# A change to a kernel

A Trainium2 kernel in Tile for eight cores. Each change is traced through the code before it is run; then its result is given, and at the end why.

## The inputs

From the reference program:

~~~python
kernel_name = 'mk_seq_postln_d1_jaxref_r4_d491ce'
~~~

The reference program's inputs, by name, type and shape, before any split over the cores:

~~~text
L0_attn_x: bfloat16 [2, 2048, 256]
L0_attn_Wq_w: bfloat16 [256, 256]
L0_attn_Wq_b: bfloat16 [256]
L0_attn_Wk_w: bfloat16 [256, 256]
L0_attn_Wk_b: bfloat16 [256]
L0_attn_Wv_w: bfloat16 [256, 256]
L0_attn_Wv_b: bfloat16 [256]
L0_attn_convq_w: bfloat16 [256, 256, 3]
L0_attn_convq_b: bfloat16 [256]
L0_attn_convk_w: bfloat16 [256, 256, 3]
L0_attn_convk_b: bfloat16 [256]
L0_attn_qproj_w: bfloat16 [256, 512]
L0_attn_qproj_b: bfloat16 [256]
L0_attn_kproj_w: bfloat16 [256, 512]
L0_attn_kproj_b: bfloat16 [256]
L0_attn_tau1_w: bfloat16 [512, 1, 3]
L0_attn_tau1_b: bfloat16 [512]
L0_attn_tau2_w: bfloat16 [16, 512, 1]
L0_attn_tau2_b: bfloat16 [16]
L0_attn_del1_w: bfloat16 [512, 1, 3]
L0_attn_del1_b: bfloat16 [512]
L0_attn_del2_w: bfloat16 [16, 512, 1]
L0_attn_del2_b: bfloat16 [16]
L0_attn_out_w: bfloat16 [256, 256]
L0_attn_out_b: bfloat16 [256]
L0_ffn_weight: bfloat16 [256, 256]
L0_ffn_bias: bfloat16 [256]
L0_ffn_delta_w: bfloat16 [256, 8]
L0_ffn_delta_act: bfloat16 [1]
~~~

## The kernel

This version passes the check below. Parts that the changes do not touch are left out, as marked.

~~~python
from concourse import mybir
import concourse.bass as bass
f32 = mybir.dt.float32
bf16 = mybir.dt.bfloat16
i32 = mybir.dt.int32
ACT = mybir.ActivationFunctionType
ALU = mybir.AluOpType
AX = mybir.AxisListType
L, D = 2048, 256
GROUPS = [list(range(8))]
UQ = 256
NU = 16
# ... lines 13 to 23 left out
def kernel(tc, ins, outs):
    nc = tc.nc
    I = {k.replace("L0_attn_", "").replace("L0_ffn_", "f_"): v for k, v in ins.items()}
    out = outs[0]
    x = I["x"]
    pid = nc.partition_id()
    a_ = nc.snap(pid // 4)
    g_ = nc.snap(pid % 4)
    dr = nc.dram_tensor("gates", [8, 32, 512], bf16)
    with tc.tile_pool(name="sb", bufs=1) as sb, tc.tile_pool(
        name="wk", bufs=2
    ) as wk, tc.tile_pool(name="ps", bufs=1, space=bass.MemoryType.PSUM) as ps:
        def psA(shape, dt=f32):
            return ps.tile(shape, dt, name="psA", tag="A", bufs=2)
        def psB(shape, dt=f32):
# ... lines 39 to 54 stand in the diff
        nc.scalar.dma_start(out=P_sb[64:128, :], in_=I["kproj_w"][:, :])
        nc.scalar.dma_start(out=P_sb[0:64, :], in_=I["qproj_w"][:, :])
        for n, e in (("k", nc.sync), ("q", nc.scalar)):
            C_sb[n] = sb.tile([128, 2, 768], bf16, name="C_" + n)
            e.dma_start(
                out=C_sb[n][:], in_=I["conv%s_w" % n].rearrange("(oc p) i j -> p oc (i j)", p=128)
            )
        for n in ("k", "q"):
            W_sb[n] = sb.tile([128, 2, 256], bf16, name="W_" + n)
            nc.sync.dma_start(
                out=W_sb[n][:], in_=I["W%s_w" % n].rearrange("(ic p) c -> p ic c", p=128)
            )
        ident = sb.tile([128, 128], bf16, name="ident")
        zero = sb.tile([128, 512], bf16, name="zero")
        nc.vector.memset(zero[:], 0.0)
        nc.vector.memset(ident[:], 1.0)
        nc.gpsimd.affine_select(
            out=ident[:], in_=ident[:], compare_op=ALU.is_equal, fill=0.0, base=0,
            pattern=[[-1, 128]], channel_multiplier=1,
        )
        b1 = sb.tile([128, 8], bf16, name="b1")
        for k, n in enumerate(("tau1_b", "del1_b")):
            nc.gpsimd.dma_start(
                out=b1[:, 4 * k : 4 * k + 4].rearrange("p (cc par) -> p cc par", cc=2),
                in_=I[n].rearrange("(cc p par) -> p cc par", cc=2, p=128),
            )
        Wt2 = sb.tile([32, 512], bf16, name="Wt2")
        nc.gpsimd.dma_start(out=Wt2[0:16, :], in_=I["tau2_w"].rearrange("h c one -> h (c one)"))
        nc.gpsimd.dma_start(out=Wt2[16:32, :], in_=I["del2_w"].rearrange("h c one -> h (c one)"))
        b2 = sb.tile([32, 1], bf16, name="b2")
        nc.gpsimd.dma_start(out=b2[0:16, :], in_=I["tau2_b"].rearrange("(h one) -> h one", one=1))
        nc.gpsimd.dma_start(out=b2[16:32, :], in_=I["del2_b"].rearrange("(h one) -> h one", one=1))
        bqk = {}
        for n, e in (("k", nc.gpsimd), ("q", nc.sync)):
            t = sb.tile([128, 2, 2], bf16, name="bb_" + n)
            e.dma_start(out=t[:, 0, :], in_=I["W%s_b" % n].rearrange("(ic p) -> p ic", p=128))
            e.dma_start(out=t[:, 1, :], in_=I["conv%s_b" % n].rearrange("(ic p) -> p ic", p=128))
            pb = sb.tile([128, 1], bf16, name="pb_" + n)
            for half in range(2):
                e.dma_start(
                    out=pb[64 * half : 64 * half + 64, :],
                    in_=I["%sproj_b" % n].rearrange("(h one) -> h one", one=1),
                )
            bqk[n] = (t, pb)
        Wv_sb = sb.tile([64, 256], bf16, name="Wv_sb")
        nc.sync.dma_start(out=Wv_sb[:], in_=I["Wv_w"][:, :])
        ow_sb = sb.tile([128, 2, 256], bf16, name="ow_sb")
        fw_sb = sb.tile([128, 2, 256], bf16, name="fw_sb")
        dw_sb = sb.tile([128, 2, 8], bf16, name="dw_sb")
# ... lines 104 to 110 stand in the diff
            nc.sync.dma_start(out=fw_sb[:], in_=I["f_weight"].rearrange("(oc p) c -> p oc c", p=128))
            nc.sync.dma_start(out=dw_sb[:], in_=I["f_delta_w"].rearrange("(oc p) c -> p oc c", p=128))
            nc.sync.dma_start(
                out=da_sb[:], in_=I["f_delta_act"].rearrange("(a b) -> a b", a=1).to_broadcast([128, 1])
            )
            nc.sync.dma_start(
                out=ob_sb[:], in_=I["out_b"].rearrange("(a b) -> a b", a=1).to_broadcast([128, 256])
            )
# ... lines 119 to 125 stand in the diff
                    "one p qb c -> (one p) qb c"
                ),
            )
# ... lines 129 to 136 stand in the diff
            QX = sb.tile([128, 2, 2048], bf16, name="QX")
            KX = sb.tile([128, 2, 2048], bf16, name="KX")
            scl = sb.tile([32, 1], f32, name="scl")
            nc.vector.memset(scl[:], 0.5)
            nc.vector.memset(scl[0:16, :], 0.125)
            W2T = sb.tile([128, 8, 32], bf16, name="W2T")
            nc.vector.memset(W2T[:], 0.0)
            cb = {n: sb.tile([128, 1], f32, name="cb_" + n) for n in "qk"}
            for n in "qk":
                nc.vector.memset(cb[n][:], 0.0)
            for b in (32, 96):
                nc.vector.memset(cb["q"][b : b + 16], 1.0)
                nc.vector.memset(cb["q"][b : b + 1], 0.0)
# ... lines 150 to 159 stand in the diff
                for n in range(4):
                    for cc in range(2):
                        nc.tensor.transpose(
                            pt[:, cc, 128 * n : 128 * n + 128],
                            x_sb[:, 4 * g4 + n, 128 * cc : 128 * cc + 128],
# ... lines 165 to 171 stand in the diff
            xo = sb.tile([128, 2, 514], bf16, name="xo")
            nc.vector.tensor_copy(xo[:], xT[:, :, bass.ds(g_ * 512 + 1, 514)])
            b1f = sb.tile([128, 8], f32, name="b1f")
            nc.vector.tensor_copy(b1f[:], b1[:])
            b2h = sb.tile([32, 1], f32, name="b2h")
# ... lines 177 to 194 stand in the diff
                nc.tensor.transpose(
                    pt[:, i, :], Wt2[:, cc * 256 + par : cc * 256 + 256 : 2], ident[0:32, 0:32]
                )
            nc.vector.tensor_copy(W2T[:, 0:4, 0:16], pt[:, :, 0:16])
            nc.vector.tensor_copy(W2T[:, 4:8, 16:32], pt[:, :, 16:32])
            PT = sb.tile([128, 4, 128], bf16, name="PT")
# ... lines 201 to 207 stand in the diff
                pb_ = psB([128, 2, 3, 64])
                for qk, n in enumerate(("q", "k")):
                    hs = slice(64 * qk, 64 * qk + 64)
                    for j in range(3):
                        for oc in range(2):
                            nc.tensor.matmul(
                                pb_[:, qk, j, :],
                                lhsT=C_sb[n][:, oc, ic * 384 + j : ic * 384 + 384 : 3],
                                rhs=PT[:, 2 + oc, hs],
                                start=(oc == 0), stop=(oc == 1 and j != 1),
                            )
                        if j == 1:
                            nc.tensor.matmul(
                                pb_[:, qk, j, :], lhsT=ident[:], rhs=PT[:, ic, hs], start=False, stop=True
                            )
                nc.vector.tensor_copy(Bh[:, ic], pb_[:])
                nc.vector.tensor_tensor(Bl[:, ic], pb_[:], Bh[:, ic], op=ALU.subtract)
            Ah = sb.tile([128, 2, 2, 3, 64], bf16, name="Ah")
            Al = sb.tile([128, 2, 2, 3, 64], bf16, name="Al")
            def foldA(cc):
                pa_ = psB([128, 2, 192])
                for qk, n in enumerate(("q", "k")):
                    k = 0
                    for ic in range(2):
                        for bt in (Bh, Bl):
                            nc.tensor.matmul(
                                pa_[:, qk, :], lhsT=W_sb[n][:, ic, 128 * cc : 128 * cc + 128],
                                rhs=bt[:, ic, qk].rearrange("p j h -> p (j h)"),
                                start=(k == 0), stop=(k == 3),
                            )
                            k += 1
                nc.vector.tensor_copy(Ah[:, cc].rearrange("p a j h -> p a (j h)"), pa_[:])
                nc.vector.tensor_tensor(
# ... lines 241 to 257 stand in the diff
            nc.vector.tensor_scalar(td[:], tg[:], scl[:], scl[:], op0=ALU.mult, op1=ALU.add)
            with tc.collective(replica_groups=GROUPS, shared_outs=[dr[:]], sems=1) as cc_:
                (recv,) = cc_.sems
                inc = cc_.remote_dma_broadcast_einops(dr[:], td[:], remote_sem=recv, repeat="R p f -> S R p f")
                cc_.wait_inc(recv, inc, acquire=[dr[:]])
            tb = sb.tile([128, 2, 512], bf16, name="tb")
# ... lines 264 to 274 stand in the diff
                    ident[:].rearrange("q (ap hh d) -> q ap hh d", hh=2, d=16),
                )
            btot, bed = {}, {}
            def biases(n):
# ... lines 279 to 298 stand in the diff
                nc.vector.tensor_copy(bc[:, 0:4], pbz[:])
                nc.vector.tensor_copy(bc[:, 4:5], pbias[:])
                tot = sb.tile([128, 1], f32, name="btot_" + n)
                nc.vector.tensor_reduce(tot[:], bc[:], axis=AX.X, op=ALU.add)
                btot[n], bed[n] = tot, bc
# ... lines 304 to 314 stand in the diff
                                t0 = 512 * (2 * pair + half) + j + 1
                                nc.tensor.matmul(
                                    pp[64 * half : 64 * half + 64, :], lhsT=at[:, cc, qk, j, :],
                                    rhs=xT[:, cc, t0 : t0 + 512], start=(k == 0), stop=(k == 11),
                                )
                            k += 1
                return pp
            def edge(n, pair, pp):
                if pair == 0:
                    nc.vector.tensor_tensor(pp[0:64, 0:1], pp[0:64, 0:1], bed[n][0:64, 0:1], op=ALU.subtract)
                else:
                    nc.vector.tensor_tensor(
                        pp[64:128, 511:512], pp[64:128, 511:512], bed[n][64:128, 2:3], op=ALU.subtract
                    )
            def kpieces(pair, pp):
                edge("k", pair, pp)
                nc.scalar.activation(hi["k"][:, pair], pp[:], ACT.Identity, bias=btot["k"][:])
# ... lines 332 to 351 stand in the diff
                e.tensor_tensor(qf[:, pair, cs], qp[:, pair, cs], tb[:, pair, cs], op=ALU.mult)
                nc.scalar.copy(hi["q"][:, pair, cs], qf[:, pair, cs])
                e.tensor_tensor(lo["q"][:, pair, cs], qf[:, pair, cs], hi["q"][:, pair, cs], op=ALU.subtract)
            def qrep(pair, ch):
                cs = slice(256 * ch, 256 * ch + 256)
                for p in range(2):
                    pq = psB([128, 2, 256])
                    for half in range(2):
                        for m, t in enumerate((hi, lo)):
                            nc.tensor.matmul(
                                pq[:, half], lhsT=sel[:, m, half, p, :], rhs=t["q"][:, pair, cs],
                                start=(m == 0), stop=(m == 1),
                            )
                    dst = QX[:, p, 1024 * pair : 1024 * pair + 1024].rearrange("q (a b) -> q a b", a=2)[:, :, cs]
                    nc.scalar.activation(dst, pq[:], ACT.Identity, bias=cb["q"][:])
# ... lines 367 to 388 stand in the diff
                nc.gpsimd.memset(t[:], 0.0)
            VX = sb.tile([128, 16, 4, 32], bf16, name="VX")
            nc.gpsimd.memset(VX[:], 1.0)
# ... lines 392 to 401 stand in the diff
                    nc.tensor.transpose(pt[:, cc, :], Wv_sb[:, 128 * cc : 128 * cc + 128], ident[0:64, 0:64])
                nc.scalar.copy(WvT[:], pt[:])
            def vproj(hf):
                pv = psB([128, 8, 64])
                for n in range(8):
                    for cc in range(2):
                        t0 = 2 + 128 * (8 * hf + n)
                        nc.tensor.matmul(
                            pv[:, n, :], lhsT=xT[:, cc, t0 : t0 + 128], rhs=WvT[:, cc, :],
                            start=(cc == 0), stop=(cc == 1),
                        )
                nc.scalar.copy(
                    VX[:, 8 * hf : 8 * hf + 8, :, 0:16], pv[:].rearrange("p n (h d) -> p n h d", h=4)
                )
            def q1():
                pq1 = project("q", 1)
# ... lines 418 to 447 stand in the diff
                for qb in range(4):
                    nc.gpsimd.tensor_tensor(xres[:, qb], xr[:, qb], obf[:], op=ALU.add)
            sca = sb.tile([128, 17], f32, name="sca")
            scb = sb.tile([128, 17], f32, name="scb")
            rscb = sb.tile([128, 17], f32, name="rscb")
            wmul = sb.tile([128, 16], f32, name="wmul")
            fwf = sb.tile([128, 512], f32, name="fwf")
            def scales():
                nc.scalar.activation(sca[:, 0:16].rearrange("p (a b) -> p a b", a=2), dw_sb[:], ACT.Tanh, scale=4.0)
                nc.scalar.activation(sca[:, 16:17], da_sb[:], ACT.Tanh, scale=4.0)
                nc.scalar.activation(scb[:], sca[:], ACT.Exp, scale=0.34657359027997264)
                nc.scalar.activation(rscb[:], sca[:], ACT.Exp, scale=-0.34657359027997264)
                nc.gpsimd.tensor_scalar(wmul[:], scb[:, 0:16], scb[:, 16:17], None, op0=ALU.mult)
                nc.gpsimd.tensor_copy(fwf[:], fw_sb[:].rearrange("p a b -> p (a b)"))
            def quantise(dst, src, nb, inv_extra, mul_extra, e, sfx):
                am = wk.tile([128, nb], f32, name="am" + sfx)
                s3 = src.rearrange("p (b k) -> p b k", k=32)
                nc.vector.tensor_reduce(am[:], s3, axis=AX.X, op=ALU.max, apply_absolute_value=True)
                e.tensor_scalar(am[:], am[:], 1e-30, None, op0=ALU.max)
                pw = wk.tile([128, nb], f32, name="pw" + sfx)
# ... lines 468 to 470 left out
                iv = wk.tile([128, nb], f32, name="iv" + sfx)
                nc.vector.reciprocal(iv[:], pw[:])
                if len(inv_extra.shape) == 2 and inv_extra.shape[1] == 1:
                    e.tensor_scalar(iv[:], iv[:], inv_extra, 4.0, op0=ALU.mult, op1=ALU.mult)
                else:
                    nc.vector.scalar_tensor_tensor(iv[:], iv[:], 4.0, inv_extra, op0=ALU.mult, op1=ALU.mult)
                if mul_extra is not None:
                    e.tensor_tensor(pw[:], pw[:], mul_extra, op=ALU.mult)
                e.tensor_scalar(pw[:], pw[:], 0.25, None, op0=ALU.mult)
                xs = wk.tile([128, nb * 32], f32, name="xs" + sfx)
                e.tensor_tensor(
                    xs[:].rearrange("p (b k) -> p b k", k=32), s3,
                    iv[:].unsqueeze(2).to_broadcast([128, nb, 32]), op=ALU.mult,
                )
                e.tensor_scalar(xs[:], xs[:], 6.0, -6.0, op0=ALU.min, op1=ALU.max)
                yield
                mg = wk.tile([128, nb * 32], f32, name="mg" + sfx)
# ... lines 488 to 490 left out
                e.tensor_scalar(mg[:], mg[:], 1.0, 6291456.0, op0=ALU.max, op1=ALU.mult)
                e.tensor_tensor(xs[:], xs[:], mg[:], op=ALU.add)
                e.tensor_tensor(xs[:], xs[:], mg[:], op=ALU.subtract)
                e.tensor_tensor(
                    dst.rearrange("p (b k) -> p b k", k=32), xs[:].rearrange("p (b k) -> p b k", k=32),
                    pw[:].unsqueeze(2).to_broadcast([128, nb, 32]), op=ALU.mult,
                )
            fwq = sb.tile([128, 2, 256], bf16, name="fwq")
            fwT = sb.tile([128, 2, 256], bf16, name="fwT")
            wq = quantise(
                fwq[:].rearrange("p a b -> p (a b)"), fwf[:], 16, rscb[:, 0:16], wmul[:], nc.gpsimd, "w"
            )
            def fwt(dc):
                pt = psB([128, 2, 128], bf16)
                for oc in range(2):
                    nc.tensor.transpose(pt[:, oc, :], fwq[:, oc, 128 * dc : 128 * dc + 128], ident[:])
                nc.scalar.copy(fwT[:, dc, :].rearrange("p (a b) -> p a b", a=2), pt[:])
            Osb = {}
# ... lines 509 to 515 stand in the diff
                q0 = UQ * qs + 128 * qt
                b = 64 * hh
                tl = psA([128, 1024])
                for c in range(2):
                    k0 = 1024 * kh + 512 * c
                    nc.tensor.matmul(
                        tl[:, 512 * c : 512 * c + 512], lhsT=QX[b : b + 64, p, q0 : q0 + 128],
                        rhs=KX[b : b + 64, p, k0 : k0 + 512], start=True, stop=True,
                    )
                nc.vector.tensor_reduce(mx[:, qt, hh, kh : kh + 1], tl[:], axis=AX.X, op=ALU.max)
                if s == 3 and hh == 1:
# ... lines 527 to 529 left out
            def mpath(u):
                qs, p = divmod(u, 2)
                q0 = UQ * qs
                mn = mneg[u % 2]
                pm = psB([128, 256])
                for qt in range(2):
                    nc.tensor.matmul(
                        pm[:, 128 * qt : 128 * qt + 128], lhsT=mn[:, qt, :], rhs=ident[:], start=True, stop=True
                    )
                for hh in range(2):
                    r = 64 * hh + 32
                    nc.scalar.copy(QX[r : r + 1, p, q0 : q0 + UQ], pm[r : r + 1, :])
            Pt = {}
            def SB(j, c):
                u, s = divmod(j, 4)
                qs, p = divmod(u, 2)
                q0 = UQ * qs
                for hh in (1, 0) if c == 0 else (0, 1):
                    tl = psB([128, 2, UQ])
                    for kk in range(2):
                        kt = 4 * s + 2 * c + kk
                        b = 64 * hh
                        nc.tensor.matmul(
                            tl[:, kk, :], lhsT=KX[b : b + 64, p, 128 * kt : 128 * kt + 128],
                            rhs=QX[b : b + 64, p, q0 : q0 + UQ], start=True, stop=True,
                        )
                    pt_ = wk.tile([128, 2, UQ], bf16, name="Pt", bufs=12)
                    nc.scalar.activation(pt_[:], tl[:], ACT.Exp)
                    Pt[j, c, hh] = pt_
            def PV(j, c):
# ... lines 560 to 567 stand in the diff
                        q4 = 2 * hh + kk
                        nc.tensor.matmul(
                            po[32 * q4 : 32 * q4 + 32, :], lhsT=VX[:, kt, 2 * p + hh, :],
                            rhs=Pt[j, c, hh][:, kk, :], start=(kt < 2), stop=(kt >= 14),
                            skip_group_check=True,
# ... lines 573 to 602 stand in the diff
                ag = wk.tile([128, 2], f32, name="ag" + sfx)
                nc.vector.bn_aggr(ag[:], st[:])
                rs = wk.tile([128, 1], f32, name="rs" + sfx)
                nc.gpsimd.tensor_scalar(rs[:], ag[:, 1:2], 1e-5, None, op0=ALU.add)
                nc.gpsimd.tensor_tensor(rs[:], rs[:], mhalf[:], op=ALU.pow)
# ... lines 608 to 626 stand in the diff
                y1 = wk.tile([128, 256], f32, name="y1")
                e.tensor_scalar(y1[:], y[:], ag[:, 0:1], rs[:], op0=ALU.subtract, op1=ALU.mult)
                yield 2
                xq = wk.tile([128, 256], bf16, name="xq")
                for _ in quantise(xq[:], y1[:], 8, rscb[:, 16:17], None, e, "a"):
                    yield 2
                yb = wk.tile([128, 256], f32, name="yb")
                nc.gpsimd.tensor_tensor(yb[:], y1[:], fb_sb[:], op=ALU.add)
                yield 3
                pt_ = psB([128, 2, 128], bf16)
                for dc in range(2):
                    nc.tensor.transpose(pt_[:, dc, :], xq[:, 128 * dc : 128 * dc + 128], ident[:])
                xqT = wk.tile([128, 2, 128], bf16, name="xqT")
                nc.scalar.copy(xqT[:], pt_[:])
                yield 1
                pz = psB([128, 256])
                for dc in range(2):
                    nc.tensor.matmul(pz[:], lhsT=xqT[:, dc, :], rhs=fwT[:, dc, :], start=(dc == 0), stop=(dc == 1))
                z = wk.tile([128, 256], f32, name="z")
                nc.vector.tensor_tensor(z[:], pz[:], yb[:], op=ALU.add)
                ag, rs = ln_stats(z[:], "b")
                zo = wk.tile([128, 256], bf16, name="zo")
                e.tensor_scalar(zo[:], z[:], ag[:, 0:1], rs[:], op0=ALU.subtract, op1=ALU.mult)
                ev = wk.tile([128, 8, 256], bf16, name="ev")
# ... lines 651 to 653 left out
                    c_.wait_inc(rv, inc, acquire=[ev[:]])
                for b in range(2):
                    (nc.sync, nc.scalar)[b if qb == 3 else 0].dma_start(
                        out=out[b, 512 * qb : 512 * qb + 512, :].rearrange("(g p) c -> p g c", p=128),
                        in_=ev[:, 4 * b : 4 * b + 4, :],
                    )
            todo = {}
            def at(step, f, *args):
                todo.setdefault(step, []).append((f, args))
            def chain(step, gen):
# ... lines 664 to 673 stand in the diff
            at(5, qsplit, 1, 0, nc.gpsimd)
            at(7, qrep, 1, 0)
            at(9, qsplit, 1, 1, nc.gpsimd)
            at(11, qrep, 1, 1)
            at(12, owt, 0)
            at(13, owt, 1)
            at(14, resid)
            at(15, scales)
            at(16, next, wq, None)
            at(18, next, wq, None)
            at(22, fwt, 0)
            at(23, fwt, 1)
            LAG = 5
            last = 64 + LAG + 1
            i = 0
            while i <= last or any(k >= i for k in todo):
                j = i - LAG
                if i < 64:
                    SA(i, 0)
                if 0 <= j < 64:
                    SB(j, 0)
                if 0 <= j - 1 < 64:
                    PV(j - 1, 0)
                if i < 64:
                    SA(i, 1)
                if i % 4 == 0 and 4 <= i <= 64:
                    mpath(i // 4 - 1)
                if 0 <= j < 64:
# ... lines 702 to 711 stand in the diff
~~~

## The check

Each version is built for the chip and then run in the instruction-level simulator with its race detector on. The run must end, and the outputs must be finite and agree with the reference within bounds. A version can fail by a data race, a semaphore race, a deadlock, NaN or inf, wrong values, a read of memory that it has not written, or a refusal by the build. The simulator fills memory that was never written with NaN and refuses most reads of bytes that still belong to an earlier tile. Tile gives a tile its slot at its first write; tiles of one tag take their slots in the order in which the code first writes them, while other ready work may be reordered; a deadlock over slots is found when the kernel is built.

## Change 1, to the kernel above

~~~diff
--- before.py
+++ after.py
@@ -39,16 +39,16 @@
             return ps.tile(shape, dt, name="psB", tag="B", bufs=3)
         def psO(shape, dt=f32):
             return ps.tile(shape, dt, name="psO", tag="O", bufs=1)
+        wd = sb.tile([128, 2, 2, 6], bf16, name="wd")
+        for k, n in enumerate(("tau1_w", "del1_w")):
+            (nc.sync, nc.scalar)[k].dma_start(
+                out=wd[:, k], in_=I[n].rearrange("(cc p par) one j -> p cc (par one j)", cc=2, p=128)
+            )
         x_sb = sb.tile([128, 16, 256], bf16, name="x_sb")
         for q, e in enumerate((nc.sync, nc.scalar, nc.sync, nc.scalar)):
             e.dma_start(
                 out=x_sb[:, 4 * q : 4 * q + 4, :],
                 in_=x[0, 512 * q : 512 * q + 512, :].rearrange("(n p) c -> p n c", p=128),
-            )
-        wd = sb.tile([128, 2, 2, 6], bf16, name="wd")
-        for k, n in enumerate(("tau1_w", "del1_w")):
-            (nc.gpsimd, nc.sync)[k].dma_start(
-                out=wd[:, k], in_=I[n].rearrange("(cc p par) one j -> p cc (par one j)", cc=2, p=128)
             )
         C_sb, W_sb = {}, {}
         P_sb = sb.tile([128, 512], bf16, name="P_sb")
@@ -104,7 +104,7 @@
         da_sb = sb.tile([128, 1], bf16, name="da_sb")
         ob_sb = sb.tile([128, 256], bf16, name="ob_sb")
         fb_sb = sb.tile([128, 256], bf16, name="fb_sb")
-        bv_sb = sb.tile([64, 4], bf16, name="bv_sb")
+        bv_sb = sb.tile([128, 2], bf16, name="bv_sb")
         xr = sb.tile([128, 4, 256], bf16, name="xr")
         def late_loads():
             nc.sync.dma_start(out=ow_sb[:], in_=I["out_w"].rearrange("(oc p) c -> p oc c", p=128))
@@ -119,7 +119,7 @@
             nc.sync.dma_start(
                 out=fb_sb[:], in_=I["f_bias"].rearrange("(a b) -> a b", a=1).to_broadcast([128, 256])
             )
-            nc.sync.dma_start(out=bv_sb[:], in_=I["Wv_b"].rearrange("(r p) -> p r", p=64))
+            nc.sync.dma_start(out=bv_sb[:], in_=I["Wv_b"].rearrange("(r p) -> p r", p=128))
             nc.sync.dma_start(
                 out=xr[:],
                 in_=x.rearrange("one (qb g p) c -> (one g) p qb c", g=4, p=128)[bass.ds(g_, 1)].rearrange(
@@ -129,8 +129,15 @@
         E = mybir.EngineType
         with tc.manual_schedule(engines={E.PE, E.Activation, E.DVE, E.Pool}):
             warm = psO([128, 512])
-            for _ in range(10):
-                nc.tensor.matmul(warm[:], lhsT=zero[:, 0:128], rhs=zero[:], start=True, stop=True)
+            def dummies(n, t, first=True):
+                for _ in range(n):
+                    nc.tensor.matmul(
+                        t[:, 256:512], lhsT=zero[:, 0:128], rhs=zero[:, 0:256],
+                        start=first, stop=True, skip_group_check=True,
+                    )
+            gdum = sb.tile([1, 1], bf16, name="gdum")
+            nc.scalar.activation(gdum[:], zero[0:1, 0:1], ACT.Gelu)
+            dummies(14, warm)
             xT = sb.tile([128, 2, 2052], bf16, name="xT")
             nc.vector.memset(xT[:, :, 0:2], 0.0)
             nc.vector.memset(xT[:, :, 2050:2052], 0.0)
@@ -150,10 +157,10 @@
                 nc.vector.memset(cb["k"][b : b + 1], 1.0)
             sel = sb.tile([128, 4, 2, 2, 128], bf16, name="sel")
             nc.gpsimd.memset(sel[:], 0.0)
-            dg = sb.tile([128, 24, 128], bf16, name="dg")
+            dg = sb.tile([128, 18, 128], bf16, name="dg")
             wdf = sb.tile([128, 24], f32, name="wdf")
             nc.vector.tensor_copy(wdf[:], wd[:].rearrange("p a b c -> p (a b c)"))
-            for i in range(24):
+            for i in range(18):
                 nc.vector.tensor_scalar(dg[:, i, :], ident[:], wdf[:, i : i + 1], None, op0=ALU.mult)
             for g4 in range(4):
                 pt = psB([128, 2, 512], bf16)
@@ -165,7 +172,8 @@
                             ident[:],
                         )
                 dst = xT[:, :, 2 + 512 * g4 : 2 + 512 * g4 + 512]
-                if g4 % 2:
+                dummies(2, warm)
+                if g4 != 1:
                     nc.scalar.copy(dst, pt[:])
                 else:
                     nc.vector.tensor_copy(dst, pt[:])
@@ -177,18 +185,29 @@
             nc.vector.tensor_scalar(b2h[:], b2[:], 0.5, None, op0=ALU.mult)
             gl = sb.tile([128, 8, 512], bf16, name="gl")
             pg = psO([32, 512])
-            def conv(i):
+            def conv_pe(i):
                 pd = psA([128, 512])
                 for j in range(3):
                     nc.tensor.matmul(
                         pd[:], lhsT=dg[:, 3 * i + j, :], rhs=xo[:, (i // 2) % 2, j : j + 512],
                         start=(j == 0), stop=(j == 2),
                     )
-                nc.scalar.activation(gl[:, i, :], pd[:], ACT.Gelu, bias=b1f[:, i : i + 1])
-            def w2(i):
-                nc.tensor.matmul(pg[:], lhsT=W2T[:, i, :], rhs=gl[:, i, :], start=(i == 0), stop=(i == 7))
-            conv(0)
-            conv(1)
+                return pd
+            def conv_ew(i, e):
+                acc = sb.tile([128, 512], f32, name="acc%d" % i)
+                cc = (i // 2) % 2
+                e.tensor_scalar(acc[:], xo[:, cc, 0:512], wdf[:, 3 * i : 3 * i + 1], None, op0=ALU.mult)
+                for j in (1, 2):
+                    e.scalar_tensor_tensor(
+                        acc[:], xo[:, cc, j : j + 512], wdf[:, 3 * i + j : 3 * i + j + 1], acc[:],
+                        op0=ALU.mult, op1=ALU.add,
+                    )
+                return acc
+            def gelu(i, t):
+                nc.scalar.activation(gl[:, i, :], t[:], ACT.Gelu, bias=b1f[:, i : i + 1])
+            def w2(i, first, last):
+                nc.tensor.matmul(pg[:], lhsT=W2T[:, i, :], rhs=gl[:, i, :], start=first, stop=last)
+            c6 = conv_ew(6, nc.vector)
             pt = psB([128, 4, 32], bf16)
             for i in range(4):
                 cc, par = i // 2, i % 2
@@ -201,7 +220,20 @@
             pt = psB([128, 4, 128], bf16)
             for k in range(4):
                 nc.tensor.transpose(pt[:, k, :], P_sb[:, 128 * k : 128 * k + 128], ident[:])
+            c7 = conv_ew(7, nc.vector)
             nc.vector.tensor_copy(PT[:], pt[:])
+            gelu(0, conv_pe(0))
+            gelu(1, conv_pe(1))
+            gelu(2, conv_pe(2))
+            w2(0, True, False)
+            gelu(3, conv_pe(3))
+            gelu(6, c6)
+            w2(1, False, False)
+            gelu(4, conv_pe(4))
+            w2(2, False, False)
+            gelu(5, conv_pe(5))
+            w2(3, False, False)
+            gelu(7, c7)
             Bh = sb.tile([128, 2, 2, 3, 64], bf16, name="Bh")
             Bl = sb.tile([128, 2, 2, 3, 64], bf16, name="Bl")
             def foldB(ic):
@@ -241,17 +273,12 @@
                     Al[:, cc].rearrange("p a j h -> p a (j h)"), pa_[:],
                     Ah[:, cc].rearrange("p a j h -> p a (j h)"), op=ALU.subtract,
                 )
-            for i in range(2, 8):
-                conv(i)
-                w2(i - 2)
-                if i == 3:
-                    foldB(0)
-                if i == 4:
-                    foldB(1)
-                if i == 6:
-                    foldA(0)
-            w2(6)
-            w2(7)
+            foldB(0)
+            for i in (6, 4, 5, 7):
+                w2(i, False, i == 7)
+            foldB(1)
+            foldA(0)
+            foldA(1)
             tg = sb.tile([32, 512], f32, name="tg")
             nc.scalar.activation(tg[:], pg[:], ACT.Tanh, bias=b2h[:], scale=0.5)
             td = sb.tile([32, 512], bf16, name="td")
@@ -264,11 +291,10 @@
             for pair in range(2):
                 for half in range(2):
                     src = dr[bass.ds(a_ * 4 + (2 * pair + half), 1), bass.ds(g_ * 4, 4), :]
-                    (nc.sync, nc.scalar)[half].dma_start(
+                    (nc.sync, nc.gpsimd)[half].dma_start(
                         out=tb[64 * half : 64 * half + 64, pair, :],
                         in_=src.rearrange("one h t -> (one h) t").unsqueeze(1).to_broadcast([4, 16, 512]),
                     )
-            foldA(1)
             for s, r0 in ((2, 0), (2, 16), (3, 48), (0, 0), (0, 48), (1, 16)):
                 nc.vector.tensor_copy(
                     sel[:, s].rearrange("q a p (hh r) -> q (a p) hh r", hh=2)[:, :, :, r0 : r0 + 16],
@@ -279,20 +305,20 @@
                 qk = "qk".index(n)
                 bt_, pbias = bqk[n]
                 pbz = psB([128, 4])
-                for half in range(2):
-                    o = pbz[64 * half : 64 * half + 64]
-                    for j in range(3):
-                        k = 0
-                        for ic in range(2):
-                            for bt in (Bh, Bl):
+                for j in range(3):
+                    k = 0
+                    for ic in range(2):
+                        for bt in (Bh, Bl):
+                            for half in range(2):
                                 nc.tensor.matmul(
-                                    o[:, j : j + 1], lhsT=bt[:, ic, qk, j, :], rhs=bt_[:, 0, ic : ic + 1],
-                                    start=(k == 0), stop=(k == 3),
+                                    pbz[64 * half : 64 * half + 64, j : j + 1], lhsT=bt[:, ic, qk, j, :],
+                                    rhs=bt_[:, 0, ic : ic + 1], start=(k == 0), stop=(k == 3),
                                 )
-                                k += 1
-                    for oc in range(2):
+                            k += 1
+                for oc in range(2):
+                    for half in range(2):
                         nc.tensor.matmul(
-                            o[:, 3:4], lhsT=PT[:, 2 + oc, 64 * qk : 64 * qk + 64],
+                            pbz[64 * half : 64 * half + 64, 3:4], lhsT=PT[:, 2 + oc, 64 * qk : 64 * qk + 64],
                             rhs=bt_[:, 1, oc : oc + 1], start=(oc == 0), stop=(oc == 1),
                         )
                 bc = sb.tile([128, 5], f32, name="bc_" + n)
@@ -304,11 +330,12 @@
             hi = {n: sb.tile([128, 2, 512], bf16, name="hi_" + n) for n in "qk"}
             lo = {n: sb.tile([128, 2, 512], bf16, name="lo_" + n) for n in "qk"}
             qp = sb.tile([128, 2, 512], f32, name="qp")
-            def project(n, pair):
+            def project(n, pair, ccs=(0, 1), pp=None):
                 qk = "qk".index(n)
-                pp = psB([128, 512])
-                k = 0
-                for cc in range(2):
+                if pp is None:
+                    pp = psB([128, 512])
+                k = 6 * ccs[0]
+                for cc in ccs:
                     for at in (Ah, Al):
                         for j in range(3):
                             for half in range(2):
@@ -332,20 +359,31 @@
                 nc.vector.scalar_tensor_tensor(
                     lo["k"][:, pair], pp[:], btot["k"][:], hi["k"][:, pair], op0=ALU.add, op1=ALU.subtract
                 )
-            def krep(pair):
+            def krep(pair, p, pool, half_ev):
+                pk = [psB([128, 512]) for _ in range(2)] if pool == "B" else psA([128, 2, 512])
+                for m, t in enumerate((hi, lo)):
+                    for half in range(2):
+                        hb = slice(64 * half, 64 * half + 64)
+                        nc.tensor.matmul(
+                            pk[half][:] if pool == "B" else pk[:, half],
+                            lhsT=sel[hb, 2 + m, half, p, :], rhs=t["k"][hb, pair],
+                            start=(m == 0), stop=(m == 1),
+                        )
+                for half in range(2):
+                    dst = KX[:, p, 1024 * pair + 512 * half : 1024 * pair + 512 * half + 512]
+                    src = pk[half][:] if pool == "B" else pk[:, half]
+                    if half == half_ev:
+                        nc.vector.tensor_scalar(dst, src, cb["k"][:], None, op0=ALU.add)
+                    else:
+                        nc.scalar.activation(dst, src, ACT.Identity, bias=cb["k"][:])
+            def kdelta(pair):
                 for p in range(2):
-                    pk = psA([128, 2, 512])
-                    for half in range(2):
-                        for m, t in enumerate((hi, lo)):
-                            nc.tensor.matmul(
-                                pk[:, half], lhsT=sel[:, 2 + m, half, p, :], rhs=t["k"][:, pair],
-                                start=(m == 0), stop=(m == 1),
-                            )
-                    dst = KX[:, p, 1024 * pair : 1024 * pair + 1024].rearrange("q (a b) -> q a b", a=2)
-                    if p == 0:
-                        nc.scalar.activation(dst, pk[:], ACT.Identity, bias=cb["k"][:])
-                    else:
-                        nc.vector.tensor_scalar(dst, pk[:], cb["k"][:], None, op0=ALU.add)
+                    for hh in range(2):
+                        src = dr[bass.ds(a_ * 4 + 2 * pair, 2), bass.ds(g_ * 4 + (16 + 2 * p + hh), 1), :]
+                        (nc.sync, nc.gpsimd)[p if pair == 0 else 0].dma_start(
+                            out=KX[64 * hh + 33 : 64 * hh + 34, p, 1024 * pair : 1024 * pair + 1024],
+                            in_=src.rearrange("r one t -> one r t"),
+                        )
             qf = sb.tile([128, 2, 512], f32, name="qf")
             def qsplit(pair, ch, e):
                 cs = slice(256 * ch, 256 * ch + 256)
@@ -367,22 +405,17 @@
             pk0 = project("k", 0)
             biases("k")
             kpieces(0, pk0)
-            pk1 = project("k", 1)
-            kpieces(1, pk1)
-            krep(0)
-            krep(1)
-            for p in range(2):
-                for hh in range(2):
-                    src = dr[bass.ds(a_ * 4, 4), bass.ds(g_ * 4 + (16 + 2 * p + hh), 1), :]
-                    nc.sync.dma_start(
-                        out=KX[64 * hh + 33 : 64 * hh + 34, p, :], in_=src.rearrange("r one t -> one r t")
-                    )
             pq0 = project("q", 0)
+            krep(0, 0, "A", 1)
+            krep(0, 1, "A", 1)
+            kdelta(0)
             biases("q")
             edge("q", 0, pq0)
             nc.scalar.activation(qp[:, 0], pq0[:], ACT.Identity, bias=btot["q"][:])
+            pk1 = project("k", 1, (0,))
             qsplit(0, 0, nc.vector)
             qrep(0, 0)
+            project("k", 1, (1,), pk1)
             late_loads()
             mneg = [sb.tile([128, 2, 128], bf16, name="mneg%d" % i) for i in range(2)]
             for t in mneg:
@@ -392,10 +425,8 @@
             WvT = sb.tile([128, 2, 64], bf16, name="WvT")
             mhalf = sb.tile([128, 1], f32, name="mhalf")
             nc.gpsimd.memset(mhalf[:], -0.5)
-            selO = sb.tile([128, 2, 64], bf16, name="selO")
-            selL = sb.tile([128, 2, 64], bf16, name="selL")
-            nc.gpsimd.memset(selO[:], 0.0)
-            nc.gpsimd.memset(selL[:], 0.0)
+            selN = sb.tile([128, 34], bf16, name="selN")
+            nc.gpsimd.memset(selN[:], 0.0)
             def wvt():
                 pt = psB([128, 2, 64], bf16)
                 for cc in range(2):
@@ -418,30 +449,29 @@
                 edge("q", 1, pq1)
                 nc.scalar.activation(qp[:, 1], pq1[:], ACT.Identity, bias=btot["q"][:])
             def selectors():
-                for t, off in ((selO, 0), (selL, 16)):
-                    for p in range(2):
-                        for q4 in range(4):
-                            c0 = (2 * p + q4 // 2) * 16
-                            nc.gpsimd.affine_select(
-                                out=t[32 * q4 : 32 * q4 + 32, p, c0 : c0 + 16],
-                                in_=t[32 * q4 : 32 * q4 + 32, p, c0 : c0 + 16],
-                                compare_op=ALU.not_equal, fill=1.0, base=-off,
-                                pattern=[[-1, 16]], channel_multiplier=1,
-                            )
-            owT = sb.tile([64, 4, 256], bf16, name="owT")
-            def owt(oc):
-                pt = psB([64, 4, 128], bf16)
-                for r in range(4):
-                    nc.tensor.transpose(pt[:, r, :], ow_sb[:, oc, 64 * r : 64 * r + 64], ident[:])
-                nc.scalar.copy(owT[:, :, 128 * oc : 128 * oc + 128], pt[:])
+                for q4 in range(4):
+                    hh = q4 // 2
+                    rows = slice(32 * q4, 32 * q4 + 32)
+                    for c0, w, off in ((16 * hh, 16, 0), (32 + hh, 1, 16)):
+                        nc.gpsimd.affine_select(
+                            out=selN[rows, c0 : c0 + w], in_=selN[rows, c0 : c0 + w],
+                            compare_op=ALU.not_equal, fill=1.0, base=-off,
+                            pattern=[[-1, w]], channel_multiplier=1,
+                        )
+            owT = sb.tile([128, 2, 256], bf16, name="owT")
+            def owt(ch):
+                pt = psB([128, 2, 128], bf16)
+                for oc in range(2):
+                    nc.tensor.transpose(pt[:, oc, :], ow_sb[:, oc, 128 * ch : 128 * ch + 128], ident[:])
+                nc.scalar.copy(owT[:, ch, :].rearrange("p (a b) -> p a b", a=2), pt[:])
             obf = sb.tile([128, 256], f32, name="obf")
             xres = sb.tile([128, 4, 256], f32, name="xres")
             def resid():
                 pob = psB([128, 256])
-                for r in range(4):
+                for r in range(2):
                     nc.tensor.matmul(
-                        pob[:], lhsT=bv_sb[:, r : r + 1].to_broadcast([64, 128]), rhs=owT[:, r, :],
-                        start=(r == 0), stop=(r == 3),
+                        pob[:], lhsT=bv_sb[:, r : r + 1].to_broadcast([128, 128]), rhs=owT[:, r, :],
+                        start=(r == 0), stop=(r == 1),
                     )
                 nc.scalar.copy(obf[:], pob[:])
                 nc.gpsimd.tensor_tensor(obf[:], obf[:], ob_sb[:], op=ALU.add)
@@ -509,7 +539,7 @@
             def SA(i, hh):
                 u, s = divmod(i, 4)
                 qs, p = divmod(u, 2)
-                qt, kh = divmod(s, 2)
+                qt, kh = divmod(s, 2) if u else (s % 2, s // 2)
                 if s == 0 and hh == 0:
                     Osb["mx", u] = wk.tile([128, 2, 2, 2], f32, name="mx", bufs=3)
                 mx = Osb["mx", u]
@@ -560,8 +590,8 @@
                 u, s = divmod(j, 4)
                 qs, p = divmod(u, 2)
                 if s == 0 and c == 0:
-                    Osb["ps", u] = psO([128, UQ])
-                po = Osb["ps", u]
+                    Osb["ps", u] = psO([128, 512])
+                po = Osb["ps", u][:, 0:UQ]
                 for kk in range(2):
                     for hh in range(2):
                         kt = 4 * s + 2 * c + kk
@@ -573,30 +603,31 @@
                         )
                 if s == 3 and c == 1:
                     ob = wk.tile([128, UQ], bf16, name="Osb", bufs=3)
-                    nc.scalar.copy(ob[:], po[:])
+                    nc.scalar.copy(ob[:], po)
                     Osb["sb", u] = ob
             snd = {}
-            def norm(qs):
+            def norm(u):
+                qs, p = divmod(u, 2)
                 qb, h = divmod(qs, 2)
-                if h == 0:
-                    snd[qb] = wk.tile([64, 8, 128], bf16, name="snd")
-                pn = psB([64, 2, UQ])
-                for k, sl in enumerate((selO, selL)):
-                    for p in range(2):
-                        nc.tensor.matmul(
-                            pn[:, k, :], lhsT=sl[:, p, :], rhs=Osb["sb", 2 * qs + p][:],
-                            start=(p == 0), stop=(p == 1),
-                        )
-                rl = wk.tile([64, UQ], f32, name="rl")
-                nc.vector.reciprocal(rl[:], pn[:, 1, :])
+                if p == 0 and h == 0:
+                    snd[qb] = wk.tile([128, 8, 64], bf16, name="snd")
+                pn = psB([128, 2, 34])
+                for t in range(2):
+                    nc.tensor.matmul(
+                        pn[:, t, :], lhsT=Osb["sb", u][:, 128 * t : 128 * t + 128], rhs=selN[:],
+                        start=True, stop=True,
+                    )
+                rl = wk.tile([128, 2, 2], f32, name="rl")
+                nc.vector.reciprocal(rl[:], pn[:, :, 32:34])
                 nc.vector.tensor_tensor(
-                    snd[qb][:, 2 * h : 2 * h + 2, :],
-                    pn[:, 0, :].rearrange("p (a b) -> p a b", a=2),
-                    rl[:].rearrange("p (a b) -> p a b", a=2), op=ALU.mult,
-                )
-                (nc.vector if qs == 7 else nc.gpsimd).tensor_copy(
-                    snd[qb][:, 4 + 2 * h : 4 + 2 * h + 2, :], snd[qb][:, 2 * h : 2 * h + 2, :]
-                )
+                    snd[qb][:, 2 * h : 2 * h + 2, 32 * p : 32 * p + 32].rearrange("q t (h d) -> q t h d", h=2),
+                    pn[:, :, 0:32].rearrange("q t (h d) -> q t h d", h=2),
+                    rl[:].unsqueeze(3).to_broadcast([128, 2, 2, 16]), op=ALU.mult,
+                )
+                if p == 1:
+                    (nc.vector if u == 15 else nc.gpsimd).tensor_copy(
+                        snd[qb][:, 4 + 2 * h : 4 + 2 * h + 2, :], snd[qb][:, 2 * h : 2 * h + 2, :]
+                    )
             def ln_stats(y, sfx):
                 st = wk.tile([128, 6], f32, name="st" + sfx)
                 nc.vector.bn_stats(st[:], y)
@@ -608,19 +639,27 @@
                 return ag, rs
             def post(qb):
                 e = nc.vector if qb == 3 else nc.gpsimd
-                rc = wk.tile([64, 8, 128], bf16, name="rc")
+                rc = wk.tile([128, 8, 64], bf16, name="rc")
                 with tc.collective(replica_groups=GROUPS, shared_outs=[rc[:]], sems=1) as c_:
                     (rv,) = c_.sems
                     inc = c_.remote_dma_broadcast_einops(
                         rc[:], snd[qb][:], remote_sem=rv, rearrange="R p S t -> S p R t"
                     )
                     c_.wait_inc(rv, inc, acquire=[rc[:]])
-                own = wk.tile([64, 4, 128], bf16, name="own")
-                e.tensor_copy(own[:], rc[:, bass.ds(a_ * 4, 4), :])
-                yield 4
+                own = wk.tile([128, 256], bf16, name="own")
+                e.tensor_copy(
+                    own[:].rearrange("p (r c) -> p r c", r=4), rc[:, bass.ds(a_ * 4, 4), :]
+                )
+                yield 3
+                pt_ = psB([128, 2, 128], bf16)
+                for ch in range(2):
+                    nc.tensor.transpose(pt_[:, ch, :], own[:, 128 * ch : 128 * ch + 128], ident[:])
+                oT = wk.tile([128, 2, 128], bf16, name="oT")
+                nc.scalar.copy(oT[:], pt_[:])
+                yield 1
                 ph = psB([128, 256])
-                for r in range(4):
-                    nc.tensor.matmul(ph[:], lhsT=own[:, r, :], rhs=owT[:, r, :], start=(r == 0), stop=(r == 3))
+                for ch in range(2):
+                    nc.tensor.matmul(ph[:], lhsT=oT[:, ch, :], rhs=owT[:, ch, :], start=(ch == 0), stop=(ch == 1))
                 y = wk.tile([128, 256], f32, name="y")
                 nc.vector.tensor_tensor(y[:], ph[:], xres[:, qb], op=ALU.add)
                 ag, rs = ln_stats(y[:], "a")
@@ -664,10 +703,19 @@
                 n = next(gen, None)
                 if n is not None:
                     at(step + n, chain, step + n, gen)
+            def k1a():
+                kpieces(1, pk1)
+            def k1b(p):
+                krep(1, p, "B", -1)
+                if p == 1:
+                    kdelta(1)
+            at(0, k1a)
             at(0, qsplit, 0, 1, nc.gpsimd)
-            at(1, wvt)
-            at(1, qrep, 0, 1)
-            at(2, vproj, 0)
+            at(1, k1b, 0)
+            at(1, k1b, 1)
+            at(2, wvt)
+            at(2, qrep, 0, 1)
+            at(3, vproj, 0)
             at(3, vproj, 1)
             at(4, selectors)
             at(4, q1)
@@ -702,10 +750,16 @@
                     SB(j, 1)
                 if 0 <= j - 1 < 64:
                     PV(j - 1, 1)
-                    if (j - 1) % 8 == 7:
-                        at(i + (j < 64), norm, (j - 1) // 8)
+                    if j < 64:
+                        dummies(1, Osb["ps", (j - 1) // 4], False)
+                    if (j - 1) % 4 == 3:
+                        at(i + (j < 64), norm, (j - 1) // 4)
                     if (j - 1) % 16 == 15:
                         at(i + (j < 64), lambda s, q: chain(s, post(q)), i + (j < 64), (j - 1) // 16)
+                elif i < 64:
+                    if i == 0:
+                        warm = psO([128, 512])
+                    dummies(8, warm)
                 for f, args in todo.pop(i, []):
                     f(*args)
                 i += 1
~~~

### Trace

1. Inventory.
   - Loads: `wd` moves first, on sync/scalar; `bv_sb` becomes [128,2].
   - Warm-up: `dummies` writes columns 256:512 of a tag O bank; `gdum` is new.
   - `dg` shrinks to 18; the xT copies change engine.
   - Conv: units 6 and 7 run on the Vector engine into `acc6`/`acc7`; w2 is reordered; the folds move.
   - `tb` half 1 loads from gpsimd.
   - `biases` swaps its loops; `project` can be split; `krep` uses 64-row operands; `kdelta` is split by pair.
   - `selN`, `owT` and `resid` get new layouts.
   - SA order changes for u = 0; `po` becomes a slice; `norm` runs per u; `post` transposes `own`.
   - Scheduling gains `k1a`, `k1b` and dummies in the loop.

2. Conv. `wdf` column 3i+j holds i = 4k+2cc+par. PE units 0..5 read `dg` 0..17, all written by `range(18)`. Units 6 and 7 use `wdf` 18..23 with cc = (i//2)%2 = 1, as before. `acc` is first written by `tensor_scalar`, then updated in place at equal indices.

   The order of w2 is 0,1,2,3,6,4,5,7. `start` is only on 0 and `last` only at `i == 7`, so the group is complete. All eight `gl` slices are written above their w2. Tag A has two slots: `conv_pe(2)` waits for gelu 0, which needs only `conv_pe(0)`. gelu 6 waits for `c6` on DVE, which needs nothing from later PE work. No cycle forms.

3. Tag O, one slot. `warm` is last written in the g4 loop, before `pg`'s first write at `w2(0, True, False)`. `pg` is last read by the Tanh. The second `warm` is first written at i = 0 and used through i = 5 (j-1 = -1). `Osb["ps",0]` is first written at i = 6. The lifetimes do not overlap in code order.

4. Do the `start=False` dummies damage `po`? They write 0·0 to columns 256:512, while `po` is columns 0:256. The first PV of each u has kt = 0,1 with q4 = 2hh+kk, so `start` hits all four quadrants and clears the whole bank's bits, as the Trainium skill's PSUM page says. The first dummy therefore overwrites with zero and later ones add zero. They clear no bits, so `po`'s sums survive.

   At s = 3 the dummy follows `nc.scalar.copy(ob[:], po)` in the same bank. This is one tensor, so the bank-level dependency makes PE wait for ACT. That copy sits behind Exps whose matmuls were issued earlier on PE, so the wait ends.

5. `krep`. `sel` is filled from `ident` viewed as `(ap hh d)`, so column group a is nonzero only on rows 64a..64a+63. Dropping the other 64 rows loses only zeros. Both operands start at 64·half.

   Do two row tiles meet in one bank? Half 0 writes `pk[:, 0]` and half 1 `pk[:, 1]`, 2 KiB each, hence different banks; in pool B they are separate tiles. Within one call each bank sees only one row tile, which answers the rule that different row tiles are not able to access the same PSUM bank at the same time. In pool A one half is read by DVE and the other by ACT, in different banks too.

6. `project("k", 1, (0,))` runs k = 0..5 and the `(1,)` call k = 6..11, so start and stop each occur once per half. `pk1` holds one of three tag B slots until `k1a`. Between lie the two `pq` tiles of `qrep(0, 0)`, which fit the other two. `pq0` is last read before `pk1` starts. In the loop, i = 0 uses only tag A before `k1a`, the first item of todo 0. No slot deadlock appears.

7. KX and QX before use. SA(0) and SA(1) have (qt,kh) = (0,0),(1,0), so they read KX 0:1024, written by `krep(0, …)` and `kdelta(0)`. SA(2) has kh = 1 and reads KX 1024:2048, written by `k1b` at the end of i = 1; `kdelta(1)` follows both p. SA(3) is (1,1), so `mx` is full by s = 3. `krep` writes rows 33 and 97 before `kdelta` overwrites them, and Tile orders that overlap.

   `qrep(0, 0)` writes QX 0:256 and 512:768, covering qs = 0. `qrep(0, 1)` at step 2 gives 256:512, needed from i = 8. `mpath(0)` at i = 4 comes after it. `vproj` at step 3 precedes PV(0) at i = 6.

   `kdelta`'s source is [1,2,512] for 1024 elements, the same four-block order cut in two.

8. `biases`. For each j, k runs 0..3 with both halves inside. The halves lie in quadrants 0-1 and 2-3, whose bits are separate. A new j starts after the previous column has finished, so only bits are cleared.

9. `norm`. `lhsT` is [128,128] and `rhs` [128,34], so the output is [128 queries, 34] and two of them use 272 bytes. `selN` sends row d of quadrant q4 to column 16hh+d, and row 16 (the ones in VX) to 32+hh; both kk quadrants add. The t = 1 start clears only bits of the finished t = 0 columns. `rl` is [128,2,2], broadcast over 16. The product reads one PSUM tensor and one SBUF tensor, which VectorE allows. `snd` column 32p+16hh+d matches the old c0 = 16(2p+hh).

   Blocks 2h+t run 0..3, and 4..7 are copied at p = 1, after both p are written. For u = 3, j-1 = 15: `norm` is queued before the chain at the same step. At u = 15, j = 64, both are queued at the current i, before `todo.pop`.

10. `post`. `rc[:, a*4+r]` has 64 channels, so `own` column is 64r+c, the order of `out_w`'s input channels. The transpose of chunk ch pairs channel 128ch+p with `owT[p, ch]`, which `owt` writes from `ow_sb[:, oc, 128*ch…]`. `bv_sb` with p=128 pairs the same way. The transposes are bf16 into bf16 PSUM, with even, unit-step runs. `owt` at 12 and 13 precedes `resid` at 14 and the first `post`.

11. Space. Two `acc` tiles add 4 KiB. `dg` saves 1.5 KiB, `owT` 1 KiB, and `snd`, `rc`, `own` and `rl` several KiB more over two buffers. PSUM remains 4+3+1 banks.

12. New queues. `tb` half 1 and two `kdelta` transfers go through gpsimd as plain copies without cast, legal there. They read `dr` after `wait_inc(..., acquire=[dr[:]])`, and Tile supplies their waits.

13. Weighing. No fault was found. The riskiest access is the dummy into the live `po` bank, closed by `start=(kt < 2)` on all quadrants together with the 256:512 column split. Next is the row-tiled `krep`, closed by `pk[:, half]` being a bank each. The forecast is a pass.

Verdict before the run: it passes the check (chance of passing: 84 in 100).

### Result

The version passed the check.

## Why change 1 passed

A near version deadlocked:

~~~text
concourse.bass_interp.DeadlockException: Deadlock detected!
Tile psO_314 (needed by I-352, InstMatmult from kernel.py::209) is waiting for a slot of tag 'O' of pool 'ps' (bufs=1); all of that tag's slots are held by psO_199.
If the tiles on a line above must be live at the same time, raise bufs= for their tag or give some of them another tag.
Core 0, ins I-354, InstMatmult from kernel.py::191 deadlocked waiting for instruction I-352, InstMatmult from kernel.py::209 to start in instruction I-354
Core 0, ins I-355, InstMatmult from kernel.py::191 deadlocked waiting for instruction I-354, InstMatmult from kernel.py::191 to start in instruction I-355
[cut]
~~~

From that version to this one:

~~~diff
--- before.py
+++ after.py
@@ -130,13 +130,13 @@
         with tc.manual_schedule(engines={E.PE, E.Activation, E.DVE, E.Pool}):
             warm = psO([128, 512])
-            def dummies(n, t=None):
+            def dummies(n, t, first=True):
                 for _ in range(n):
                     nc.tensor.matmul(
-                        (warm if t is None else t)[:, 256:512], lhsT=zero[:, 0:128], rhs=zero[:, 0:256],
-                        start=True, stop=True, skip_group_check=True,
+                        t[:, 256:512], lhsT=zero[:, 0:128], rhs=zero[:, 0:256],
+                        start=first, stop=True, skip_group_check=True,
                     )
             gdum = sb.tile([1, 1], bf16, name="gdum")
             nc.scalar.activation(gdum[:], zero[0:1, 0:1], ACT.Gelu)
-            dummies(14)
+            dummies(14, warm)
             xT = sb.tile([128, 2, 2052], bf16, name="xT")
             nc.vector.memset(xT[:, :, 0:2], 0.0)
@@ -173,5 +173,5 @@
                         )
                 dst = xT[:, :, 2 + 512 * g4 : 2 + 512 * g4 + 512]
-                dummies(2)
+                dummies(2, warm)
                 if g4 != 1:
                     nc.scalar.copy(dst, pt[:])
@@ -752,5 +752,5 @@
                     PV(j - 1, 1)
                     if j < 64:
-                        dummies(1, Osb["ps", (j - 1) // 4])
+                        dummies(1, Osb["ps", (j - 1) // 4], False)
                     if (j - 1) % 4 == 3:
                         at(i + (j < 64), norm, (j - 1) // 4)
@@ -758,5 +758,7 @@
                         at(i + (j < 64), lambda s, q: chain(s, post(q)), i + (j < 64), (j - 1) // 16)
                 elif i < 64:
-                    dummies(8)
+                    if i == 0:
+                        warm = psO([128, 512])
+                    dummies(8, warm)
                 for f, args in todo.pop(i, []):
                     f(*args)
~~~

The fragile place is tag O, whose pool line gives `bufs=1`. Its users take that one slot in turn: `warm`, `pg`, in this version a second `warm`, then each `Osb["ps", u]`. A tile keeps its slot until its last access.

In the near version `dummies(8)` in the main loop defaulted to the first `warm`. Its last write therefore came after w2, although `pg` is first written in w2. The message says this: `psO_314`, needed by I-352, waits for a slot held by `psO_199`. Counted from the hunk headers, line 209 is the matmul in `w2`, so these are `pg` and the first `warm`, the only tile of the tag written before it. I-354 and I-355, likely the matmuls of `conv_pe(3)`, queue behind I-352, and the releasing dummies stand later still on the same PE order.

Here `if i == 0: warm = psO([128, 512])` gives the loop its own tile. The first `warm` ends in the transpose loop, before `pg`. The second lives from i = 0 to 5, after the Tanh has read `pg` and before PV(0) at i = 6. The rule comes from the message and the pool line.

The added `False` guards something else: by the PSUM page a `start=True` dummy would clear the bits under `po`'s open sums, so later PV matmuls would overwrite. No run shows that; the near version stopped in the build.

On a chip. No chip run of this version is shown, and a pass in the simulator leaves that open.

The trace in hindsight. The forecast was right. Step 3 decided it: it follows tag O from `warm` to `pg` to the second `warm` to `Osb["ps",0]`, with i = 0 to 5 and 6 correct. Step 4 closes the bit-clearing risk soundly: the `start=False` dummies clear no bits.

Step 6 is false where it says "i = 0 uses only tag A before `k1a`": `dummies(8, warm)` also writes a tag O tile there, since the `elif` runs before `todo.pop`. No tag B tile is taken there, so its conclusion stands. The pass settles, for the simulator, the split `project`, the row-tiled `krep` and the loop's dummies.

To carry over. When filler matmuls are added over a one-slot PSUM tag, find the last access of each tile on that tag and check that it precedes the next tile's first write in engine order. For fillers inside an open accumulation bank, also check that they do not set `start`.
